# A change to a kernel

A Trainium2 kernel in raw Bass. Each change is traced through the code before it is run; then its result is given, and at the end why.

## The inputs

From the reference program:

~~~python
kernel_name = 'mk_adaln_d1_jaxref_r8_d071d9'
_drawn_inputs = setup_inputs
def setup_inputs(seed: int=0):
    np.random.seed(seed)
    _w = jnp.asarray
    def _L0_attn_setup():
        import jax, jax.numpy as jnp
        import numpy as np
        BLOCK_H = 32
        BLOCK_W = 32
        N_FEAT = 512
        K_FEAT = 512
        key = jax.random.key(seed)
        k1, k2, k3 = jax.random.split(key, 3)
        data = jax.random.normal(k1, (4, 128, K_FEAT), dtype=jnp.float32)
        weight = jax.random.normal(k2, (N_FEAT, K_FEAT), dtype=jnp.float32) * 0.02
        nb, kb = (N_FEAT // BLOCK_H, K_FEAT // BLOCK_W)
        block_pattern = jax.random.randint(k3, (nb, kb), 0, 2, dtype=jnp.int32)
        mask = jnp.repeat(jnp.repeat(block_pattern, BLOCK_H, axis=0), BLOCK_W, axis=1)
        return {'data': data, 'weight': weight, 'mask': mask}
    _L0_attn_in = _L0_attn_setup()
    def _L0_ffn_setup():
        import jax, jax.numpy as jnp
        import numpy as np
        HIDDEN = 512
        INTER = 1376
        SPARSITY = 0.5
        def _ternary_weight(key, out_dim, in_dim, sparsity):
            k_mask, k_sign = jax.random.split(key)
            nonzero = jax.random.bernoulli(k_mask, 1.0 - sparsity, (out_dim, in_dim))
            sign = jnp.where(jax.random.bernoulli(k_sign, 0.5, (out_dim, in_dim)), 1.0, -1.0)
            return (nonzero * sign).astype(jnp.float32)
        key = jax.random.key(seed)
        kx, kg, ku, kd, ksg, ksu, ksd = jax.random.split(key, 7)
        x = jax.random.normal(kx, (4, 256, HIDDEN), dtype=jnp.float32)
        Wg = _ternary_weight(kg, INTER, HIDDEN, SPARSITY)
        Wu = _ternary_weight(ku, INTER, HIDDEN, SPARSITY)
        Wd = _ternary_weight(kd, HIDDEN, INTER, SPARSITY)
        ag = jax.random.uniform(ksg, (INTER,), dtype=jnp.float32, minval=0.5, maxval=1.5) / np.sqrt(HIDDEN)
        au = jax.random.uniform(ksu, (INTER,), dtype=jnp.float32, minval=0.5, maxval=1.5) / np.sqrt(HIDDEN)
        ad = jax.random.uniform(ksd, (HIDDEN,), dtype=jnp.float32, minval=0.5, maxval=1.5) / np.sqrt(INTER)
        return {'x': x, 'Wg': Wg, 'Wu': Wu, 'Wd': Wd, 'ag': ag, 'au': au, 'ad': ad}
    _L0_ffn_in = _L0_ffn_setup()
    _L0_c = _w((lambda *s: np.random.randn(*s).astype(np.float32) * 0.05)(2, 512))
    _L0_wmod = _w((lambda *s: np.random.randn(*s).astype(np.float32) * 0.05)(512, 6 * 512) * 512 ** (-0.5))
    _d = {'L0_attn_data': _L0_attn_in['data'], 'L0_attn_weight': _L0_attn_in['weight'], 'L0_attn_mask': _L0_attn_in['mask'], 'L0_ffn_Wg': _L0_ffn_in['Wg'], 'L0_ffn_Wu': _L0_ffn_in['Wu'], 'L0_ffn_Wd': _L0_ffn_in['Wd'], 'L0_ffn_ag': _L0_ffn_in['ag'], 'L0_ffn_au': _L0_ffn_in['au'], 'L0_ffn_ad': _L0_ffn_in['ad'], 'L0_c': _L0_c, 'L0_wmod': _L0_wmod}
    _x0 = _d['L0_attn_data']
    _d['L0_attn_data'] = jax.random.normal(jax.random.fold_in(jax.random.key(seed), 1), (2, 512, 512), dtype=_x0.dtype)
    del _x0
    return _d
def setup_inputs(seed=0):
    import zlib
    import numpy as np
    out = dict(_drawn_inputs(seed))
    spreads = {}
    factors = {'L0_ffn_ag': 3.044, 'L0_ffn_au': 3.55, 'L0_ffn_ad': 3.581}
    for name, (base, spread) in spreads.items():
        noise = np.random.default_rng([zlib.crc32(name.encode()), seed]).standard_normal(out[name].shape)
        drawn = base * np.exp(spread * noise) if base else spread * noise
        out[name] = jnp.asarray(drawn.astype(out[name].dtype))
    for name, factor in factors.items():
        out[name] = (out[name] * factor).astype(out[name].dtype)
    return out
~~~

## The kernel

This version passes the check below. Parts that the changes do not touch are left out, as marked.

~~~python
from contextlib import ExitStack
import concourse.bass as bass
from concourse import mybir
F32 = mybir.dt.float32
F32R = mybir.dt.float32r
I32 = mybir.dt.int32
U16 = mybir.dt.uint16
U8 = mybir.dt.uint8
ALU = mybir.AluOpType
ACT = mybir.ActivationFunctionType
AX_X = mybir.AxisListType.X
AX_XY = mybir.AxisListType.XY
P = 128
D = 512
KT = D // P
NB = 2
TT = 4
SEQ = TT * P
F = 1376
C = -(-F // P)
FT = F - (C - 1) * P
BLK = 32
NBLK = D // BLK
EPS = 1e-5
GATE_MIN = 0.25
STEPS = NB * C
WARM_UP = 17
BY_POOL = TT
SETS = 4
SET_OF = [0, 1, 1, 2]
GATE_AT = 2 * KT
BLK_BANK = [7, 6, 7, 7]
MOST = 3 * KT
H1_CHUNK = C + -NB * KT * SEQ // (3 * D)
TURN_CHUNK = H1_CHUNK - 4
GRP = P // BLK
XN_FIRST = 2 * TT
MOVES = [(i, j) for i in range(P // BLK) for j in range(P // BLK) if i != j]
BY_SYNC = 7
LAG = 2
FIRST_ALONE = [0, 3]
HELD = 4
HALF = D // 2
SHIFT = BLK + NB
CHECKS_AT = {0: 1, 1: 1, 2: 1, 3: 1, 4: 1, 5: 1}
FLAG_VECTOR_AT = {1: 1, 6: 2}
GROUPS = [(0, 3), (3, C - HELD), (C - HELD, C)]
GROUP_OF = [g for g, (a, b) in enumerate(GROUPS) for _ in range(a, b)]
def gu_bank(s, u):
    return 3 if (s, u) == (1, 1) else (2 * s + u + 2) % 3
def adaln_block(nc, x, att_w, att_mask, cond, mod_ln1, mod_ln2, mod_gate, w_gu, w_gu_tail, w_down,
                scales, scales_tail, down_scale, out):
    with ExitStack() as ctx:
        def sb(name, shape, dt=F32):
            return ctx.enter_context(nc.sbuf_tensor(name, shape, dt))
        def sem(name):
            return ctx.enter_context(nc.semaphore(name))
        xt = sb("xt", [P, NB * TT, D])
        xn = sb("xn", [P, TT, D])
        ht = sb("ht", [P, NB, KT, 2, SEQ], F32R)
        hbuf = sb("hbuf", [P, 2, SEQ])
        awork = sb("awork", [P, KT, D])
        maskt = sb("maskt", [P, KT, D], I32)
        in_split = sb("in_split", [P, 3, 2, D], F32R)
        modw = sb("modw", [P, 3, KT, D])
        rows = sb("rows", [P, 3, P])
        wffn = sb("wffn", [P, C, 3 * D])
        whi_gu = sb("whi_gu", [P, 2, 2 * D], F32R)
        whi_dn = sb("whi_dn", [P, 3, D], F32R)
        junk = sb("junk", [P, 3 * D], U8)
        scal = sb("scal", [P, C, 2])
        adc = sb("adc", [P, KT])
        gcol = sb("gcol", [P, 2, KT, NB])
        gscr = sb("gscr", [P, 2, KT, NB])
        gfin = sb("gfin", [P, 2, BLK])
        gturn = sb("gturn", [P, 2, BLK])
        gate_line = nc.dram_tensor("gate_line", (2, NB, KT, P), F32, kind="Internal").ap()
# ... lines 78 to 99 left out
        xb0 = early[:, TT * D:2 * TT * D].rearrange("p (i n) -> p i n", n=D)
        xturn = early[:, 2 * TT * D:3 * TT * D].rearrange("p (k s) -> p k s", s=SEQ)
        xq = modw[:, 0, :, :].rearrange("p t (j k c) -> p t j k c", j=P // BLK, k=KT)
        xb = modw[:, 1, :, :].rearrange("p t (i k c) -> p t i k c", i=P // BLK, k=KT)
        h1 = wffn[:, H1_CHUNK:C, :].rearrange("p c n -> p (c n)")[:, 0:NB * KT * SEQ]\
            .rearrange("p (b k t) -> p b k t", b=NB, k=KT)
        silu_g = awork[:, 0:2, :]
        inner = awork[:, 2:4, :]
        def raw_gu(c, u, k):
            return wffn[:, c, (u * KT + k) * P:(u * KT + k + 1) * P]
        def raw_d(c):
            return wffn[:, c, 2 * D:3 * D]
        def whi_d(s):
            return ht[:, 0, 1, 0, :] if s == STEPS - 1 else whi_dn[:, s % 3, :]
        def inner_part(s, part):
            return ht[:, 0, 0, part, :] if s == STEPS - 1 else in_split[:, s % 3, part, :]
        bank = [ctx.enter_context(nc.psum_tensor(f"bank{i}", [P, D], F32)) for i in range(8)]
        d_cond = sem("d_cond")
# ... lines 118 to 122 left out
        d_gate = [sem(f"d_gate{k}") for k in range(2)]
        d_ffn = [sem(f"d_ffn{c}") for c in range(C)]
        d_small = sem("d_small")
        d_out = sem("d_out")
        zeroed = sem("zeroed")
        tail_zero = sem("tail_zero")
        ident_z = sem("ident_z")
        ident_ok = sem("ident_ok")
        consts_ok = sem("consts_ok")
        silu_c = sem("silu_c")
        rows_done = sem("rows_done")
        rows_copied = sem("rows_copied")
        cols_done = sem("cols_done")
        cols_ok = sem("cols_ok")
        modc_ok = sem("modc_ok")
        gate_s = sem("gate_s")
        gate_a = sem("gate_a")
        gate_m = sem("gate_m")
        gcol_ok = sem("gcol_ok")
        gate_done = sem("gate_done")
        gate_ok = sem("gate_ok")
        gturn_ok = sem("gturn_ok")
        d_line = [sem(f"d_line{layer}") for layer in range(2)]
        d_gate_first = sem("d_gate_first")
        d_gates = sem("d_gates")
        msum_ok = sem("msum_ok")
        blk_done = sem("blk_done")
        keep_ok = sem("keep_ok")
        masked = sem("masked")
        bn_done = sem("bn_done")
        stats_ok = sem("stats_ok")
        veps_ok = sem("veps_ok")
        rstd_ok = sem("rstd_ok")
        xn_ok = sem("xn_ok")
        xt_done = sem("xt_done")
        h_first = sem("h_first")
        h_ok = sem("h_ok")
        h_hi = sem("h_hi")
        h_lo = sem("h_lo")
        att_done = sem("att_done")
        att_read = sem("att_read")
        x1_ok = sem("x1_ok")
        d_blocks = [sem(f"d_blocks{j}") for j in range(P // BLK)]
        kept_ok = sem("kept_ok")
        d_turn = [sem(f"d_turn{j}") for j in range(GRP)]
        checked = sem("checked")
        flagv_ok = sem("flagv_ok")
        flag_done = sem("flag_done")
        flag_ok = sem("flag_ok")
        ones_r_ok = sem("ones_r_ok")
        wgu_hi = sem("wgu_hi")
        wd_hi = sem("wd_hi")
        gate_mm = sem("gate_mm")
        up_mm = sem("up_mm")
        silu_ok = sem("silu_ok")
        inner_ok = sem("inner_ok")
        in_hi = sem("in_hi")
        in_lo = sem("in_lo")
        down_mm = sem("down_mm")
        acc_mm = sem("acc_mm")
        acc_read = sem("acc_read")
        out_ok = sem("out_ok")
        out_last = sem("out_last")
        half_mm = sem("half_mm")
        half_read = sem("half_read")
        def wait_down(eng, s):
            if s % C == C - 1:
                eng.wait_ge(acc_mm, TT * (s // C + 1))
            else:
                eng.wait_ge(down_mm, s - s // C + 1)
        def move_first(eng, n):
            i, j = MOVES[n]
            eng.dma_start(xb0[BLK * j:BLK * (j + 1), i, :], xq0[BLK * i:BLK * (i + 1), j, :])\
               .then_inc(d_turn[j], 16)
        def store_gate(eng, layer):
            eng.wait_ge(gturn_ok, layer + 1)
            line = gate_line[layer].rearrange("b k i -> (b k) i")
            for g in range(GRP):
                eng.dma_start(line[:, g * BLK:(g + 1) * BLK], gturn[BLK * g:BLK * g + NB * KT, layer, :])\
                   .then_inc(d_line[layer], 16)
        block = ctx.enter_context(nc.Block())
        @block.sync
        def _(sp):
            for t in range(TT):
                sp.dma_start(xt[:, t, :], x[t * P:(t + 1) * P, :]).then_inc(d_x[t], 16)
            def load_mask(k):
                sp.dma_start(maskt[:, k, :], att_mask[k * P:(k + 1) * P, :]).then_inc(d_mask[k], 16)
            def load_ln1(k):
                sp.dma_start(modw[:, k // 2, 2 * (k % 2):2 * (k % 2) + 2, :], mod_ln1[k])\
                  .then_inc(d_ln1[k], 16)
            def load_att(k):
                sp.dma_start(awork[:, k, :], att_w[k * P:(k + 1) * P, :]).then_inc(d_att[k], 16)
            def load_x(t):
                sp.dma_start(xt[:, t, :], x[t * P:(t + 1) * P, :]).then_inc(d_x[t], 16)
# ... lines 217 to 232 left out
            sp.dma_start(modw[:, 0, 0:2, :], mod_ln2[0][:, 0:2, :]).then_inc(d_ln2[0], 16)
            sp.wait_ge(xn_ok, XN_FIRST + TT)
            for n in range(BY_SYNC):
                move_first(sp, n)
# ... lines 237 to 240 left out
            for c in range(C):
# ... lines 242 to 245 left out
                if c < C - 1:
                    sp.dma_start(wffn[:, c, 0:2 * D], w_gu[c]).then_inc(d_ffn[c], 16)
                    sp.dma_start(raw_d(c), w_down[c * P:(c + 1) * P, :]).then_inc(d_ffn[c], 16)
                else:
                    sp.wait_ge(tail_zero, 1)
                    sp.dma_start(wffn[:, c, 0:2 * D].rearrange("p (n i) -> p n i", i=P)[:, :, 0:FT],
                                 w_gu_tail).then_inc(d_ffn[c], 16)
                    sp.dma_start(wffn[0:FT, c, 2 * D:3 * D], w_down[c * P:F, :])\
                      .then_inc(d_ffn[c], 16)
            sp.wait_ge(xn_ok, XN_FIRST + 3 * TT)
            for j in range(P // BLK):
                for i in range(P // BLK):
# ... lines 258 to 270 left out
        def _(pool):
# ... lines 272 to 276 left out
            def inverse_deviation(q, half):
                two = slice(2 * half, 2 * half + 2)
                pool.wait_ge(veps_ok, 2 * q + half + 1)
                pool.tensor_tensor(rstd[:, q, two], veps[:, q, two], mhalf[:, 0:2], ALU.pow)\
                    .then_inc(rstd_ok, 1)
            def mask_weights(k):
                pool.wait_ge(d_att[k], 16)
                pool.wait_ge(keep_ok, k + 1)
                w = awork[:, k, :].rearrange("p (b i) -> p b i", i=BLK)
                pool.tensor_tensor(w, w, keep[:, k, :].unsqueeze(2).to_broadcast([P, NBLK, BLK]),
                                   ALU.mult).then_inc(masked, 1)
            def add_to_x(b, t):
                n = b * TT + t
                pool.wait_ge(att_read, n + 1)
                pool.tensor_tensor(xt[:, n, :], xt[:, n, :], xn[:, t, :], ALU.add).then_inc(x1_ok, 1)
# ... lines 292 to 299 left out
            for b in range(NB):
                for t in range(TT):
                    add_to_x(b, t)
                inverse_deviation(2 + b, 0)
                inverse_deviation(2 + b, 1)
                if b == 0:
                    pool.wait_ge(att_done, NB * TT)
                    pool.memset(wffn[:, C - 1, :], 0.0).then_inc(tail_zero, 1)
            for n in range(BY_POOL):
                pool.wait_ge(acc_read, n + 1)
                pool.tensor_tensor(xt[:, n, :], xt[:, n, :], xn[:, n % TT, :], ALU.add)\
                    .then_inc(out_ok, 1)
        @block.scalar
        def _(act):
            act.dma_start(condt[:, :, :], cond).then_inc(d_cond, 16)
            act.wait_ge(d_cond, 16)
            act.wait_ge(zeroed, 3)
            act.activation(sc[:, :, :].rearrange("p j (i m) -> p j i m", m=SHIFT)[:, :, :, 0:NB],
                           condt[:, :, :].unsqueeze(2).to_broadcast([P, KT, MOST, NB]), ACT.Silu)\
               .then_inc(silu_c, 1)
            def copy_rows(n):
                act.wait_ge(rows_done, n + 1)
                if n == 0:
                    act.wait_ge(consts_ok, 6)
                if n == 3:
                    act.wait_ge(cols_done, 1)
                act.activation(rows[:, n % 3, :], bank[2 if n == 3 else 6][:, 0:P], ACT.Identity,
                               bias=onerow[:, 0:1]).then_inc(rows_copied, 1)
            def copy_gate(n, src):
                act.wait_ge(gate_done, n + 1)
                act.wait_ge(msum_ok, KT)
                act.activation(gates[:, n, :], src[:, :], ACT.Copy).then_inc(gate_ok, 1)
            def modulate(n):
                q, k = divmod(n, KT)
                layer, b = divmod(q, NB)
                act.wait_ge(xt_done, n + 1)
                act.wait_ge(modc_ok, SETS if layer else SET_OF[k] + 1)
                if q < 2:
                    dst = h1[:, b, k, :]
                else:
                    dst = hbuf[:, n % 2, :]
                    if n >= 10:
                        act.wait_ge(h_lo, n - 9)
                src = [bank[4 + n % 2][:, :], xturn[:, k, :], bank[n % 2][:, :], xn[:, k, :]][q]
                part = slice(0, SEQ)
                if n in FIRST_ALONE:
                    part = slice(P, SEQ)
                    act.activation(dst[:, 0:P], src[:, 0:P], ACT.Identity,
                                   bias=modc[:, layer, k, 2 + b:3 + b],
                                   scale=modc[:, layer, k, b:b + 1]).then_inc(h_first, 1)
                act.activation(dst[:, part], src[:, part], ACT.Identity,
                               bias=modc[:, layer, k, 2 + b:3 + b],
                               scale=modc[:, layer, k, b:b + 1]).then_inc(h_ok, 1)
            def check_chunk(c):
                act.wait_ge(d_ffn[c], 32)
                if c == C - 1:
                    act.wait_ge(tail_zero, 1)
                if c:
                    act.wait_ge(checked, c)
                low = wffn[:, c, :].bitcast(U16).rearrange("p (n h) -> p n h", h=2)[:, :, 0]
                act.activation(junk[:, :], low, ACT.Copy, accum_out=chk[:, c:c + 1])\
                   .then_inc(checked, 1)
            def round_gu(s):
                act.wait_ge(d_ffn[s % C], 32)
                if s >= 2:
                    act.wait_ge(up_mm, s - 1)
                act.activation(whi_gu[:, s % 2, :], wffn[:, s % C, 0:2 * D], ACT.Copy)\
                   .then_inc(wgu_hi, 1)
            def round_d(s):
                if s == STEPS - 1:
                    act.wait_ge(up_mm, C)
                elif s >= 3:
                    wait_down(act, s - 3)
                act.activation(whi_d(s), raw_d(s % C), ACT.Copy).then_inc(wd_hi, 1)
            check_at = iter(range(C))
            copy_rows(0)
            modulate(0)
            copy_rows(1)
            modulate(1)
            modulate(2)
            act.wait_ge(xn_ok, XN_FIRST + TT)
            move_first(act, BY_SYNC)
            move_first(act, BY_SYNC + 1)
            move_first(act, BY_SYNC + 2)
            move_first(act, BY_SYNC + 3)
            copy_rows(2)
            move_first(act, BY_SYNC + 4)
            modulate(3)
            copy_gate(0, bank[6])
            modulate(4)
            store_gate(act, 0)
# ... lines 391 to 410 left out
            for s in range(STEPS):
# ... lines 412 to 419 left out
                if s >= 2:
                    act.wait_ge(inner_ok, s - 1)
                act.activation(silu_g[:, s % 2, :], bank[gu_bank(s, 0)][:, :], ACT.Silu,
                               scale=scal[:, s % C, 0:1]).then_inc(silu_ok, 1)
                round_d(s)
                if s > 0:
                    for _ in range(CHECKS_AT.get(s, 0)):
                        check_chunk(next(check_at))
                if 6 <= s < 10:
# ... lines 429 to 433 left out
            for i in range(2):
                cols = slice(i * HALF, (i + 1) * HALF)
                act.wait_ge(out_last, n - BY_POOL + 1 + i)
                act.dma_start(out[n * P:(n + 1) * P, cols], xt[:, n, cols]).then_inc(d_out, 16)
        @block.vector
        def _(dve):
# ... lines 440 to 444 left out
            for g in range(P // BLK):
                s = slice(g * BLK, (g + 1) * BLK)
                dve.memset(blkones[s, s], 1.0).then_inc(consts_ok, 1)
            dve.memset(onecol[:, :], 1.0).then_inc(consts_ok, 1)
# ... lines 449 to 451 left out
            def stats(q, t):
                n = q * TT + t
                if q < 2:
                    dve.wait_ge(d_x[n], 16)
                else:
                    dve.wait_ge(x1_ok, n - NB * TT + 1)
                dve.bn_stats(bns[:, q, t, :], xt[:, n % (NB * TT), :]).then_inc(bn_done, 1)
                dve.wait_ge(bn_done, n + 1)
                dve.bn_aggr(mv[:, q, t, :], bns[:, q, t, :]).then_inc(stats_ok, 1)
                if t % 2:
                    dve.wait_ge(stats_ok, n + 1)
                    dve.tensor_scalar(veps[:, q, t - 1:t + 1], mv[:, q, t - 1:t + 1, 1], EPS, None, ALU.add)\
                       .then_inc(veps_ok, 1)
            def normalise_half(half, tiles):
                cols = slice(half * HALF, (half + 1) * HALF)
                for t in tiles:
                    if half == 0 and t % 2 == 0:
                        dve.wait_ge(rstd_ok, t // 2 + 1)
                        dve.wait_ge(stats_ok, t + 2)
                    dve.tensor_scalar(xn[:, t, cols], xt[:, t, cols], mv[:, 0, t, 0:1], rstd[:, 0, t:t + 1],
                                      ALU.subtract, ALU.mult).then_inc(xn_ok, 1)
            def normalise(q, tiles=range(TT)):
                if q == 2:
                    dve.wait_ge(xt_done, TT * q)
                if q >= 2:
                    dve.wait_ge(x1_ok, TT * (q - 1))
                if q == 3:
                    dve.wait_ge(rows_done, SETS)
                for t in tiles:
                    if t % 2 == 0:
                        dve.wait_ge(rstd_ok, 2 * q + t // 2 + 1)
                        dve.wait_ge(stats_ok, TT * q + t + 2)
                    dst, src = xn[:, t, :], xt[:, q % NB * TT + t, :]
                    if q % NB == 1:
                        dst = xq[:, t, :, :, :] if q == 3 else \
                            xq0.rearrange("p j (t k c) -> p t j k c", t=TT, c=BLK)[:, t, :, :, :]
                        dst = dst.rearrange("p j k c -> p k j c")
                        src = src.rearrange("p (k j c) -> p k j c", k=KT, c=BLK)
                    dve.tensor_scalar(dst, src, mv[:, q, t, 0:1], rstd[:, q, t:t + 1],
                                      ALU.subtract, ALU.mult).then_inc(xn_ok, 1)
            def keep_in_place(j):
                own = slice(BLK * j, BLK * (j + 1))
                dve.wait_ge(xn_ok, XN_FIRST + TT)
                dve.tensor_copy(xb0[own, j, :], xq0[own, j, :]).then_inc(kept_ok, 1)
            def transpose_first(k):
                if k == 0:
                    for j in range(GRP):
                        dve.wait_ge(d_turn[j], 16 * (GRP - 1))
                    dve.wait_ge(kept_ok, GRP)
                    dve.wait_ge(xt_done, TT)
                dve.transpose(xturn[:, k, :].rearrange("p (t i c) -> p i t c", t=TT, c=BLK),
                              xb0.rearrange("p i (t k c) -> p i t k c", t=TT, c=BLK)[:, :, :, k, :])\
                   .then_inc(xt_done, 1)
            def transpose_blocks(k):
                for j in range(P // BLK):
                    dve.wait_ge(d_blocks[j], 16 * (P // BLK))
                dve.wait_ge(xt_done, 3 * TT)
                dve.transpose(xn[:, k, :].rearrange("p (t i c) -> p t i c", t=TT, c=BLK), xb[:, :, :, k, :])\
                   .then_inc(xt_done, 1)
            def sum_mask(k):
                dve.wait_ge(d_mask[k], 16)
                dve.tensor_reduce(msum[:, k, :], maskt[:, k, :].rearrange("p (b i) -> p b i", i=BLK),
                                  AX_X, ALU.add).then_inc(msum_ok, 1)
            def keep_blocks(k):
                dve.wait_ge(blk_done, k + 1)
                dve.tensor_scalar(keep[:, k, :], bank[BLK_BANK[k]][:, 0:NBLK], 0.0, None, ALU.is_gt)\
                   .then_inc(keep_ok, 1)
            def sum_columns(use, src, first, count, dst):
                dve.wait_ge(cols_done, use + 1)
                part = src[:, 0:P].rearrange("p (j r) -> p r j", r=BLK)[:, first * NB:(first + count) * NB, :]
                return dve.tensor_reduce(dst, part, AX_X, ALU.add)
            def mod_columns(n):
                if n == SETS - 1:
                    dst = modc[:, 1, :, :]
                else:
                    dst = modc[:, 0, SET_OF.index(n):SET_OF.index(n) + SET_OF.count(n), :]
                sum_columns(n, bank[3 if n == SETS - 1 else 7], 0, 2 * dst.shape[1],
                            dst.rearrange("p k v -> p (k v)")).then_inc(modc_ok, 1)
            def gate_sums(layer):
                sum_columns(SETS - 2 + layer, bank[3 if layer else 7], GATE_AT, KT,
                            colv[:, layer, :, :].rearrange("p i b -> p (i b)")).then_inc(cols_ok, 1)
            def split(n):
                b, k = divmod(n - NB * KT, KT)
                i = n - NB * KT + 1
                dve.wait_ge(h_ok, n + 1)
                dve.tensor_copy(ht[:, b, k, 0, :], hbuf[:, n % 2, :]).then_inc(h_hi, 1)
                dve.wait_ge(h_hi, i)
                dve.tensor_tensor(ht[:, b, k, 1, :], hbuf[:, n % 2, :],
                                  ht[:, b, k, 0, :].bitcast(F32), ALU.subtract).then_inc(h_lo, 1)
            def guard_gate(layer):
# ... lines 542 to 544 left out
                by_batch = gfin[:, layer, 0:NB * KT].rearrange("p (b k) -> p k b", b=NB)
                guarded = by_batch if layer == 0 else gate
                dve.tensor_scalar(half_sign, g, 0.0, 0.5, ALU.is_ge, ALU.subtract)\
                   .then_inc(gate_s, 1)
# ... lines 549 to 563 left out
            def gate_linear(b, t):
                n = b * TT + t
                dve.wait_ge(att_done, n + 1)
                dve.wait_ge(xt_done, 3 * TT if b else TT)
                if b:
                    dve.wait_ge(d_gate_first, 16)
                    dve.wait_ge(x1_ok, TT)
                else:
                    dve.wait_ge(gate_ok, 1)
                dve.scalar_tensor_tensor(xn[:, t, :], bank[4 * b + t][:, :], 2.0, gates[:, b, :],
                                         ALU.mult, ALU.mult).then_inc(att_read, 1)
            def flag_vector(g):
                a, z = GROUPS[g]
                dve.wait_ge(checked, z)
                dve.tensor_reduce(flagv[:, g:g + 1], chk[:, a:z], AX_X, ALU.max)\
                   .then_inc(flagv_ok, 1)
            def read_flag(g):
                dve.wait_ge(flag_done, g + 1)
                dve.tensor_scalar(flags[0:1, g:g + 1], bank[3][0:1, 0:1], 0.0, None, ALU.is_gt)\
                   .then_inc(flag_ok, 1)
            def ffn_inner(s):
                c = s % C
                if s == 0:
                    dve.wait_ge(d_small, 48)
                dve.wait_ge(up_mm, s + 1)
                dve.wait_ge(silu_ok, s + 1)
                if s >= 2:
                    dve.wait_ge(in_lo, s - 1)
                dve.scalar_tensor_tensor(inner[:, s % 2, :], bank[gu_bank(s, 1)][:, :],
                                         scal[:, c, 1:2], silu_g[:, s % 2, :],
                                         ALU.mult, ALU.mult).then_inc(inner_ok, 1)
                dve.wait_ge(inner_ok, s + 1)
                if 3 <= s < STEPS - 1:
                    wait_down(dve, s - 3)
                hi, lo = inner_part(s, 0), inner_part(s, 1)
                dve.tensor_copy(hi, inner[:, s % 2, :]).then_inc(in_hi, 1)
                dve.wait_ge(in_hi, s + 1)
                dve.tensor_tensor(lo, inner[:, s % 2, :], hi.bitcast(F32), ALU.subtract)\
                   .then_inc(in_lo, 1)
            def gate_ffn(b, t):
                n = b * TT + t
                dve.wait_ge(acc_mm, n + 1)
                dve.wait_ge(d_gates, 16)
                dve.wait_ge(h_ok, 4 * TT)
                if b:
                    dve.wait_ge(out_ok, TT)
                dve.scalar_tensor_tensor(xn[:, t, :], bank[4 + t][:, :], 2.0, gates[:, 2 + b, :],
                                         ALU.mult, ALU.mult).then_inc(acc_read, 1)
            for t in range(TT):
                stats(0, t)
            sum_mask(0)
            normalise_half(0, range(2))
            keep_blocks(0)
            normalise_half(0, range(2, TT))
            mod_columns(0)
            normalise_half(1, range(TT))
            sum_mask(1)
            stats(1, 0)
            mod_columns(1)
            keep_blocks(1)
            stats(1, 1)
            stats(1, 2)
            sum_mask(2)
            stats(1, 3)
            keep_blocks(2)
            normalise(1)
            for j in range(GRP):
                keep_in_place(j)
            sum_mask(3)
            keep_blocks(3)
            mod_columns(2)
            gate_sums(0)
            guard_gate(0)
            transpose_first(0)
            for t in range(TT):
                gate_linear(0, t)
            transpose_first(1)
            transpose_first(2)
            transpose_first(3)
            for t in range(TT):
                stats(2, t)
            normalise(2)
            mod_columns(3)
            gate_sums(1)
            split(8)
            split(9)
            flag_vector(0)
            split(10)
            read_flag(0)
            split(11)
# ... lines 654 to 688 left out
            n = NB * TT - 1
            for i, src in enumerate((bank[7], bank[3])):
                cols = slice(i * HALF, (i + 1) * HALF)
                dve.wait_ge(half_mm, i + 1)
                dve.scalar_tensor_tensor(xn[:, TT - 1, cols], src[:, cols], 2.0, gates[:, 3, cols],
                                         ALU.mult, ALU.mult).then_inc(half_read, 1)
                dve.wait_ge(half_read, i + 1)
# ... lines 696 to 698 left out
        def _(pe):
            def mod_rows(blocks, dst):
                for i, (at, source) in enumerate(blocks):
                    for j in range(KT):
                        last = pe.matmul(dst[BLK * j:BLK * (j + 1), 0:P], sc[:, j, at * BLK:(at + 1) * BLK],
                                         source(j), start=(i == 0), stop=(i == len(blocks) - 1))
                last.then_inc(rows_done, 1)
            def ln1_block(k, v):
                m = modw[:, k // 2, 2 * (k % 2):2 * (k % 2) + 2, :].rearrange("p a n -> p (a n)")
                return lambda j: m[:, (2 * j + v) * P:(2 * j + v + 1) * P]
            def modw_block(slot, i):
                return lambda j: modw[:, slot, j, i * P:(i + 1) * P]
            def rows_first():
                pe.wait_ge(silu_c, 1)
                pe.wait_ge(d_ln1[0], 16)
                mod_rows([(v, ln1_block(0, v)) for v in range(2)], bank[6])
            def rows_second():
                pe.wait_ge(d_ln1[1], 16)
                pe.wait_ge(d_ln1[2], 16)
                pe.wait_ge(rows_copied, 1)
                mod_rows([(2 * k + v, ln1_block(k + 1, v)) for k in range(2) for v in range(2)], bank[6])
            def rows_third():
                pe.wait_ge(d_ln1[3], 16)
                pe.wait_ge(d_gate[0], 16)
                pe.wait_ge(rows_copied, 2)
                pe.wait_ge(keep_ok, 2)
                mod_rows([(v, ln1_block(3, v)) for v in range(2)] +
                         [(GATE_AT + i, modw_block(2, i)) for i in range(KT)], bank[6])
            def rows_last():
                pe.wait_ge(d_ln2[0], 32)
                pe.wait_ge(d_ln2[1], 16)
                pe.wait_ge(d_gate[1], 16)
                pe.wait_ge(att_read, 3)
                mod_rows([(KT * slot + i, modw_block(slot, i)) for slot in range(3) for i in range(KT)], bank[2])
            def columns(n):
                pe.wait_ge(rows_copied, n + 1)
                if n == SETS - 1:
                    pe.wait_ge(att_read, 4)
                else:
                    pe.wait_ge(keep_ok, [1, 1, KT][n])
                    if n:
                        pe.wait_ge(modc_ok, n)
                dst = bank[3 if n == SETS - 1 else 7]
                pe.transpose(dst[:, 0:P], rows[:, n % 3, :], ident[:, :]).then_inc(cols_done, 1)
            def mask_blocks(k):
                pe.wait_ge(msum_ok, k + 1)
                pe.wait_ge(consts_ok, 6)
                if k == 1:
                    pe.wait_ge(rows_copied, 2)
                elif k:
                    pe.wait_ge(keep_ok, k)
                    pe.wait_ge(modc_ok, 2)
                pe.matmul(bank[BLK_BANK[k]][:, 0:NBLK], blkones[:, :], msum[:, k, :], start=True, stop=True)\
                  .then_inc(blk_done, 1)
            def transposes(n, tiles=range(TT)):
                q, k = divmod(n, KT)
                dst = bank[4 + n % 2] if q == 0 else bank[n % 2]
                if k == 0:
                    pe.wait_ge(xn_ok, XN_FIRST + TT * q if q else tiles[-1] + 1)
                elif n == 1:
                    pe.wait_ge(xn_ok, TT)
                if n == 2:
                    pe.wait_ge(xn_ok, XN_FIRST)
                if q == 2 and k < 2:
                    pe.wait_ge(att_read, k + 1)
                elif n >= 2:
                    pe.wait_ge(h_ok, n - 1)
                for t in tiles:
                    last = pe.transpose(dst[:, t * P:(t + 1) * P], xn[:, t, k * P:(k + 1) * P],
                                        ident[:, :])
                if TT - 1 in tiles:
                    last.then_inc(xt_done, 1)
            def linear(b, k, t):
                alone = TT * b + k in FIRST_ALONE
                if t == 0 and alone:
                    pe.wait_ge(h_first, FIRST_ALONE.index(k) + 1)
                if t == (1 if alone else 0):
                    pe.wait_ge(h_ok, TT * b + k + 1)
                if t == 0:
                    if b == 0:
                        pe.wait_ge(masked, k + 1)
                if b == 1 and k == 0:
                    if t < 2:
                        pe.wait_ge(h_ok, 3 + t)
                    if t == 2:
                        pe.wait_ge(gate_ok, 1)
                last = pe.matmul(bank[4 * b + t][:, :], h1[:, b, k, t * P:(t + 1) * P],
                                 awork[:, k, :], start=(k == 0), stop=(k == KT - 1))
                if k == KT - 1:
                    last.then_inc(att_done, 1)
            def flag_sum(g):
                pe.wait_ge(flagv_ok, g + 1)
                if g == 0:
                    pe.matmul(bank[3][0:1, 0:1], flagv[:, 0:1].bitcast(F32), onecol[:, 0:1],
                              start=True, stop=True).then_inc(flag_done, 1)
                    return
                if g == 1:
                    pe.wait_ge(ones_r_ok, 1)
                    pe.wait_ge(inner_ok, 2)
                pe.matmul(bank[3][0:1, 0:2], flagv[:, g:g + 1], onecol_r[:, :], start=True, stop=True)\
                  .then_inc(flag_done, 1)
            general = []
            def load_flag(g):
                pe.wait_ge(flag_ok, g + 1)
                general.append(pe.value_load(flags[0:1, g:g + 1], min_val=0, max_val=1))
            def gate_up_product(s, u, k, part, native):
                b, c = divmod(s, C)
                w = whi_gu[:, s % 2, (u * KT + k) * P:(u * KT + k + 1) * P]
                h = ht[:, b, k, part, :]
                if native:
                    w, h = raw_gu(c, u, k), h.bitcast(F32)
                return pe.matmul(bank[gu_bank(s, u)][:, :], w, h, start=(k == 0 and part == 0),
                                 stop=(k == KT - 1 and part == 1))
            def gate_up_first():
                pe.wait_ge(wgu_hi, 1)
                pe.wait_ge(modc_ok, SETS)
                pe.wait_ge(h_ok, 11)
                def products(native):
                    for k in range(KT):
                        for part in range(2):
                            pe.wait_ge(h_lo if part else h_hi, k + 1)
                            for u in range(2):
                                last = gate_up_product(0, u, k, part, native)
                                if k == KT - 1 and part == 1:
                                    last.then_inc(up_mm if u else gate_mm, 1)
                with pe.If(general[0]):
                    products(True)
                with pe.Else():
                    products(False)
            def gate_up(s):
                b, c = divmod(s, C)
                pe.wait_ge(wgu_hi, s + 1)
                def products(native):
                    for u, done in ((0, gate_mm), (1, up_mm)):
                        if u == 1 and s > 1:
                            pe.wait_ge(silu_ok, s)
                        for k in range(KT):
                            if c == 0 and u == 0:
                                pe.wait_ge(h_lo, TT * b + k + 1)
                            for part in range(2):
                                last = gate_up_product(s, u, k, part, native)
                        last.then_inc(done, 1)
                if s == 1:
                    pe.wait_ge(h_ok, 12)
                else:
                    pe.wait_ge(inner_ok, s - 1)
                with pe.If(general[GROUP_OF[c]]):
# ... lines 846 to 848 left out
            def down_half(s, i, native):
                c = s % C
                cols = slice(i * HALF, (i + 1) * HALF)
                for part in range(2):
                    h = inner_part(s, part)[:, (TT - 1) * P:TT * P]
                    w = whi_d(s)
                    if native:
                        h, w = h.bitcast(F32), raw_d(c)
                    last = pe.matmul(bank[7 if i == 0 else 3][:, cols], h, w[:, cols],
                                     start=(c == 0 and part == 0), stop=(c == C - 1 and part == 1))
                if c == C - 1:
                    last.then_inc(half_mm, 1)
                elif i == 1 and s < STEPS - HELD:
                    last.then_inc(down_mm, 1)
            def down_product(s, t, native):
                b, c = divmod(s, C)
                for part in range(2):
                    h = inner_part(s, part)[:, t * P:(t + 1) * P]
                    w = whi_d(s)
                    if native:
                        h, w = h.bitcast(F32), raw_d(c)
                    last = pe.matmul(bank[4 + t][:, :], h, w, start=(c == 0 and part == 0),
                                     stop=(c == C - 1 and part == 1))
                if c == C - 1:
                    last.then_inc(acc_mm, 1)
                elif t == TT - 1:
                    last.then_inc(down_mm, 1)
            def down(s):
                b, c = divmod(s, C)
                pe.wait_ge(in_lo, s + 1)
                pe.wait_ge(wd_hi, s + 1)
                if c == 0:
                    if b == 0:
                        pe.wait_ge(att_read, 2 * TT)
                    else:
                        pe.wait_ge(acc_read, TT)
                        pe.wait_ge(h_ok, 4 * TT)
                def products(native):
                    for t in range(TT - b):
                        down_product(s, t, native)
                    if b == 1:
                        for i in range(2):
                            down_half(s, i, native)
                with pe.If(general[GROUP_OF[c]]):
                    products(True)
                with pe.Else():
                    products(False)
            def down_last():
                o, p, a, z = range(STEPS - HELD, STEPS)
                pe.wait_ge(in_lo, a + 1)
                pe.wait_ge(wd_hi, a + 1)
                def products(native):
                    for s in (o, p, a):
                        down_product(s, 0, native)
                    for s in (o, p):
                        down_product(s, 1, native)
                    pe.wait_ge(in_lo, z + 1)
                    pe.wait_ge(wd_hi, z + 1)
                    down_product(z, 0, native)
                    for s in (a, z):
                        down_product(s, 1, native)
                    for s in (o, p, a, z):
                        down_product(s, 2, native)
                    for i in range(2):
                        for s in (o, p, a, z):
                            down_half(s, i, native)
                with pe.If(general[-1]):
                    products(True)
                with pe.Else():
                    products(False)
            def gate_first():
                pe.wait_ge(gate_m, 1)
                for k in range(KT):
                    last = pe.transpose(bank[6][:, k * P:(k + 1) * P],
                                        gfin[:, 0, k:k + 1].to_broadcast([P, P]), ident[:, :])
                last.then_inc(gate_done, 1)
            pe.wait_ge(ident_ok, 1)
            for _ in range(WARM_UP):
                pe.matmul(bank[0][:, 0:P], ident[:, :], ident[:, :], start=True, stop=True)
            mask_blocks(0)
            rows_first()
            transposes(0, (0, 1))
            columns(0)
            transposes(0, (2, 3))
            transposes(1)
            between = {
                (0, 0): [rows_second],
                (0, 1): [lambda: columns(1), lambda: mask_blocks(1)],
                (0, 2): [lambda: transposes(2)],
                (1, 1): [lambda: mask_blocks(2), lambda: transposes(3)],
                (2, 1): [rows_third, lambda: mask_blocks(3)],
                (2, 2): [lambda: columns(2)],
                (3, 0): [gate_first],
            }
            for k in range(KT):
                for t in range(TT):
                    linear(0, k, t)
                    for more in between.get((k, t), []):
                        more()
            for k in range(KT):
                for t in range(TT):
                    linear(1, k, t)
                    if (k, t) == (1, 1):
                        rows_last()
                    if (k, t) == (1, 3):
                        columns(SETS - 1)
                    if (k, t) == (2, 0):
                        transposes(8)
                        transposes(9)
                    if (k, t) == (2, 2):
                        transposes(10)
                    if (k, t) == (2, 3):
                        transposes(11)
                    if (k, t) == (3, 0):
                        pe.wait_ge(modc_ok, SETS)
                        flag_sum(0)
                    if (k, t) == (3, 3):
                        load_flag(0)
            for s in range(STEPS):
                for g in range(1, len(GROUPS)):
                    if s == GROUPS[g][0]:
                        load_flag(g)
                if s == 0:
                    gate_up_first()
                else:
                    gate_up(s)
                for g in range(1, len(GROUPS)):
# ... lines 976 to 980 left out
def kernel(L0_attn_data, L0_attn_weight, L0_attn_mask, L0_ffn_Wg, L0_ffn_Wu, L0_ffn_Wd, L0_ffn_ag,
# ... lines 982 to 985 left out
    def c_(a):
        return np.ascontiguousarray(a)
# ... lines 988 to 991 left out
    def ln_weights(scale, shift):
        w = wmod[:, :, [scale, shift], :].reshape(KT, P, 2, KT, P)
        return w.transpose(3, 1, 0, 2, 4)
# ... lines 995 to 999 left out
    arrays = {
        "x": c_(x.reshape(NB * SEQ, D)),
        "att_w": c_(np.asarray(L0_attn_weight).T),
        "att_mask": c_(np.asarray(L0_attn_mask).T),
# ... lines 1004 to 1015 left out
    args = [nc.dram_tensor(f"in_{name}", a.shape, mybir.dt.from_np(a.dtype), kind="ExternalInput").ap()
            for name, a in arrays.items()]
    args.append(nc.dram_tensor("out_0", (NB * SEQ, D), F32, kind="ExternalOutput").ap())
# ... lines 1019 to 1022 left out
~~~

## The check

Each version is built for the chip and then run in the instruction-level simulator with its race detector on. The run must end, and the outputs must be finite and agree with the reference within bounds. A version can fail by a data race, a semaphore race, a deadlock, NaN or inf, wrong values, a read of memory that it has not written, or a refusal by the build. The simulator fills memory that was never written with NaN and refuses most reads of bytes that still belong to an earlier tile. The race detector takes semaphore waits and drains, with what follows from them, as order. Queue order serves between TensorE's matmuls and transposes, except in the row-tile case below; on another engine it does not order a compute instruction's write after an earlier compute instruction's read, whatever the distance. It also counts as data races, when nothing orders them, two engines on one PSUM bank and 32-partition quadrant, reads included; two matmuls from different row tiles of one tiling mode into one bank and quadrant; and two Pool instructions in which different Q7 cores both read or both write the same 16 partitions, the cores being counted from each operand's start partition. A wait on an engine's compute instruction covers its earlier compute instructions. Most reads of SBUF or PSUM bytes last written under another tensor's name are refused, padding included.

## Change 1, to the kernel above

~~~diff
--- before.py
+++ after.py
@@ -38,7 +38,7 @@
 MOVES = [(i, j) for i in range(P // BLK) for j in range(P // BLK) if i != j]
 BY_SYNC = 7
 LAG = 2
-FIRST_ALONE = [0, 3]
+FIRST_ALONE = {0: 2, 3: 1}
 HELD = 4
 HALF = D // 2
 SHIFT = BLK + NB
@@ -155,6 +155,7 @@
         rstd_ok = sem("rstd_ok")
         xn_ok = sem("xn_ok")
         xt_done = sem("xt_done")
+        first_turned = sem("first_turned")
         h_first = sem("h_first")
         h_ok = sem("h_ok")
         h_hi = sem("h_hi")
@@ -332,8 +333,9 @@
             def modulate(n):
                 q, k = divmod(n, KT)
                 layer, b = divmod(q, NB)
-                act.wait_ge(xt_done, n + 1)
                 act.wait_ge(modc_ok, SETS if layer else SET_OF[k] + 1)
+                if n not in FIRST_ALONE:
+                    act.wait_ge(xt_done, n + 1)
                 if q < 2:
                     dst = h1[:, b, k, :]
                 else:
@@ -343,10 +345,13 @@
                 src = [bank[4 + n % 2][:, :], xturn[:, k, :], bank[n % 2][:, :], xn[:, k, :]][q]
                 part = slice(0, SEQ)
                 if n in FIRST_ALONE:
-                    part = slice(P, SEQ)
-                    act.activation(dst[:, 0:P], src[:, 0:P], ACT.Identity,
+                    own = FIRST_ALONE[n] * P
+                    part = slice(own, SEQ)
+                    act.wait_ge(first_turned, list(FIRST_ALONE).index(n) + 1)
+                    act.activation(dst[:, 0:own], src[:, 0:own], ACT.Identity,
                                    bias=modc[:, layer, k, 2 + b:3 + b],
                                    scale=modc[:, layer, k, b:b + 1]).then_inc(h_first, 1)
+                    act.wait_ge(xt_done, n + 1)
                 act.activation(dst[:, part], src[:, part], ACT.Identity,
                                bias=modc[:, layer, k, 2 + b:3 + b],
                                scale=modc[:, layer, k, b:b + 1]).then_inc(h_ok, 1)
@@ -614,8 +619,8 @@
             sum_mask(0)
             normalise_half(0, range(2))
             keep_blocks(0)
+            mod_columns(0)
             normalise_half(0, range(2, TT))
-            mod_columns(0)
             normalise_half(1, range(TT))
             sum_mask(1)
             stats(1, 0)
@@ -755,8 +760,6 @@
                 dst = bank[4 + n % 2] if q == 0 else bank[n % 2]
                 if k == 0:
                     pe.wait_ge(xn_ok, XN_FIRST + TT * q if q else tiles[-1] + 1)
-                elif n == 1:
-                    pe.wait_ge(xn_ok, TT)
                 if n == 2:
                     pe.wait_ge(xn_ok, XN_FIRST)
                 if q == 2 and k < 2:
@@ -766,13 +769,15 @@
                 for t in tiles:
                     last = pe.transpose(dst[:, t * P:(t + 1) * P], xn[:, t, k * P:(k + 1) * P],
                                         ident[:, :])
+                    if (n, t) in ((0, 1), (3, 0)):
+                        last.then_inc(first_turned, 1)
                 if TT - 1 in tiles:
                     last.then_inc(xt_done, 1)
             def linear(b, k, t):
-                alone = TT * b + k in FIRST_ALONE
+                alone = FIRST_ALONE.get(TT * b + k, 0)
                 if t == 0 and alone:
-                    pe.wait_ge(h_first, FIRST_ALONE.index(k) + 1)
-                if t == (1 if alone else 0):
+                    pe.wait_ge(h_first, list(FIRST_ALONE).index(k) + 1)
+                if t == alone:
                     pe.wait_ge(h_ok, TT * b + k + 1)
                 if t == 0:
                     if b == 0:
@@ -925,14 +930,13 @@
             pe.wait_ge(ident_ok, 1)
             for _ in range(WARM_UP):
                 pe.matmul(bank[0][:, 0:P], ident[:, :], ident[:, :], start=True, stop=True)
+            rows_first()
             mask_blocks(0)
-            rows_first()
             transposes(0, (0, 1))
             columns(0)
             transposes(0, (2, 3))
-            transposes(1)
             between = {
-                (0, 0): [rows_second],
+                (0, 0): [lambda: transposes(1), rows_second],
                 (0, 1): [lambda: columns(1), lambda: mask_blocks(1)],
                 (0, 2): [lambda: transposes(2)],
                 (1, 1): [lambda: mask_blocks(2), lambda: transposes(3)],
~~~

### Trace

1. The diff, in order.
   - `FIRST_ALONE` becomes `{0: 2, 3: 1}`, tiles modulated ahead for n = 0 and n = 3.
   - New semaphore `first_turned`.
   - `modulate`: the `xt_done` wait moves behind the early part for n in {0, 3}. The early part reads `src[:, 0:own]` after a `first_turned` wait (bank4 for n = 0, xturn/bank5 to be settled below for n = 3).
   - DVE: `mod_columns(0)` moves ahead of `normalise_half(0, range(2, TT))` (bank7, `modc`, `xn`).
   - `transposes`: the n == 1 wait on `xn_ok` goes; an increment of `first_turned` is added at (0, 1) and (3, 0).
   - `linear`: `alone` becomes a tile count.
   - PE order: `rows_first` before `mask_blocks(0)` (banks 6, 7); `transposes(1)` moves after `linear(0, 0, 0)` (bank5, bank0).

2. `first_turned` counts. Increments come from `transposes(0, (0, 1))` at t = 1, giving 1, and from `transposes(3)` at t = 0, giving 2. No other (n, t) matches: `transposes(0, (2, 3))` has t = 2, 3. ACT waits `list(FIRST_ALONE).index(n) + 1`, which is 1 for n = 0 and 2 for n = 3. Both increments come from PE in program order, and matmuls complete in order by the Trainium skill's TensorE page, so the values are unambiguous. At (0, 1) and (3, 0) `last` is not the `TT - 1` tile, so no instruction takes two increments.

3. Removed wait for n = 1. `transposes(1)` reads `xn[:, t, 128:256]`, which lies in half 0 (columns 0 to 255). `normalise_half(0, ...)` gives `xn_ok` 1 to 4. `transposes(0, (2, 3))` waits `tiles[-1] + 1` = 4 earlier on the same engine. That wait covers all four half-0 tiles, so the removed wait on TT = 4 was redundant. For n = 2, `xn_ok` >= 8 remains.

4. `linear`. For b = 0, k = 0: `alone` = 2; t = 0 waits `h_first` >= 1, t = 2 waits `h_ok` >= 1. Tiles 0 and 1 read `h1[:, 0, 0, 0:256]`, exactly what the early activation writes (own = 256). For k = 3: `alone` = 1, `h_first` >= 2, then `h_ok` >= 4 at t = 1, and own = 128. For k = 1 and 2, `alone` = 0 and `h_ok` is awaited at t = 0. For b = 1 the keys 4 to 7 are absent, so the wait falls at t = 0. The reads have their writers.

5. Could the new orders deadlock? PE: `rows_first` needs `silu_c` and `d_ln1[0]`; `mask_blocks(0)` needs `msum_ok` 1; `transposes(0, (0, 1))` needs `xn_ok` 2; `columns(0)` needs `rows_copied` 1 and `keep_ok` 1. DVE: `sum_mask(0)`, two half tiles, `keep_blocks(0)` (needs `blk_done` 1), then `mod_columns(0)` (needs `cols_done` 1). Everything PE needs up to `columns(0)` lies before `mod_columns(0)` on DVE. `rows_copied` 1 comes from `copy_rows(0)`, first in the printed ACT sequence ahead of `modulate(0)`. `modulate(0)` then needs `modc_ok` 1 and `first_turned` 1, and its second part needs `xt_done` 1 from tiles 2 and 3, which need `xn_ok` 4 from DVE. No cycle.

6. Moved `transposes(1)`. `linear(0, 0, 0)` needs `h_first` 1, `masked` 1 and writes bank0; neither needs `transposes(1)`. ACT's next, `copy_rows(1)`, needs `rows_second`, which follows `transposes(1)` in the (0, 0) list. `modulate(1)` needs `xt_done` 2, already issued. `rows_second` needs `rows_copied` 1. This closes. The swap of `rows_first` and `mask_blocks(0)` touches bank6 and bank7 separately, and `columns(0)` enters bank7 only after `keep_ok` 1.

7. PSUM banks around the early read for n = 0. ACT reads `bank[4][:, 0:256]` on all 128 partitions. PE writes `bank[4]` columns 256 to 511 in `transposes(0, (2, 3))`. Same bank, same four quadrants; disjoint columns do not help, since the Trainium skill's PSUM page says any two different engines on one bank and quadrant collide, even at disjoint columns. Is there an order?
   - ACT before PE: PE's waits after `columns(0)` are only `xn_ok` >= 4. That count comes from DVE, whose chain behind it is `mod_columns(0)` (waits `cols_done`), `rstd_ok`, `stats_ok`. None waits on `h_first` or `h_ok`. So nothing holds PE behind the early ACT read.
   - PE before ACT: the early activation waits `modc_ok` >= 1 and `first_turned` >= 1. `modc_ok` 1 follows `columns(0)`, which PE issued before tiles 2 and 3, and `first_turned` 1 comes from tile 1. Neither covers tiles 2 and 3; `xt_done` >= 1, which does, is now awaited only after the read.
   
   The DVE reorder even puts both sides behind the same event: `mod_columns(0)` releases ACT, and `normalise_half` of tiles 2 and 3 right after it releases PE. The pair is unordered both ways.

8. The case n = 3. `divmod(3, 4)` gives q = 0, so `src` is `bank[4 + 1]`, bank5; the xturn option of step 1 does not apply. `first_turned` 2 is raised by tile 0 of `transposes(3)`. PE goes straight on to tiles 1, 2, 3 in bank5 with no wait, while ACT may read `bank[5][:, 0:128]`. ACT's other wait, `modc_ok` >= `SET_OF[3] + 1` = 3, needs `cols_done` 3 from `columns(2)`, which PE issues at (2, 2), later than `transposes(3)` at (1, 1). `mod_columns(2)` waits that transpose, and a wait on PE covers its earlier instructions, so tiles 1 to 3 are complete by then. This second place is ordered, through the modulation columns.

9. Could the same argument rescue n = 0? It needs `columns(n)` to come after the last tile. Here `columns(0)` sits between `transposes(0, (0, 1))` and `transposes(0, (2, 3))`, so it covers only tiles 0 and 1. In the earlier code the full `xt_done` >= 1 wait preceded the read. Step 7 stands.

10. Weighing. Counts, operands, data content and progress all hold; the n = 3 early read is ordered by `modc_ok` 3. The one fault is on bank4: ScalarE's read of columns 0 to 255 and TensorE's transposes of tiles 2 and 3 have no wait between them in either direction, a bank and quadrant conflict that the detector counts as a data race. It needs no special timing to be unordered and comes early in the run. The forecast is a data race.

Verdict before the run: it fails with a data race (chance of passing: 3 in 100).

### Result

The version failed with a data race.

~~~text
PsumBankConflict: PSUM bank conflict (core 0): PE WRITE(bank4) and the earlier Activation READ(bank4) both use PSUM bank 4, partitions 0-31, and nothing orders them: the earlier instruction is Activation instruction #4 and engine PE is only synchronized with Activation instructions through #3.
Prior Instruction I-219 : ACT Activation wait:S[first_turned]>=1 out=[dt.float32@wffn_set+12288:[[16896, 128], [1, 256]]] in=[dt.float32@bank4_set:[[512, 128], [1, 256]], dt.float32@modc_set+2:[[32, 128], [1, 1]], dt.float32@modc_set:[[32, 128], [1, 1]], 0] func=ActivationFunctionType.Identity  update:S[h_first]++1
Current Instruction I-1097 :  PE Matmult wait:S[xn_ok]>=4 out=[dt.float32@bank4_set+256:[[512, 128], [1, 128]]] in=[dt.float32@ident_set:[[128, 128], [1, 128]], dt.float32@xn_set+1024:[[2048, 128], [1, 128]]] start_tensor_calc=True stop_tensor_calc=True is_transpose=True tile_size=(128, 128) tile_position=(0, 0) 
~~~

## Trying a fix

Step 7 found this: Activation I-219, waiting `first_turned` >= 1, reads bank4 columns 0 to 255, and PE I-1097, waiting `xn_ok` >= 4, writes from 256. PE needs a wait on that read, which `h_first` 1 signals; step 8 shows n = 3 ordered.

~~~diff
--- before.py
+++ after.py
@@ -935,4 +935,5 @@
             transposes(0, (0, 1))
             columns(0)
+            pe.wait_ge(h_first, 1)
             transposes(0, (2, 3))
             between = {
~~~

PE now writes tiles 2 and 3 only after the early read has finished, so bank4 is ordered. The new risk is a deadlock: `h_first` 1 needs `first_turned` 1 and `modc_ok` 1, which rest on tiles 0 and 1 and on `columns(0)`, all issued before the wait. No count changes. The second `h_first` increment follows the first on ScalarE, so the wait is unambiguous. A fault hidden behind the first remains possible in left-out lines. Chance of passing: 93 in 100.

The patched version passed the check.

The run confirms that `pe.wait_ge(h_first, 1)` orders the bank 4 pair and causes no deadlock; the patched version was not run on a chip. It cures the fault and keeps the two-tile early read, but gives up the overlap of that read with the transposes of tiles 2 and 3. Tiles 0 and 1, and the early read with them, could instead go to bank 5, next written by `transposes(1)`, after `linear(0, 0, 0)` has waited for `h_first`; that was not run.

## Why change 1 failed

The deciding rule is on the Trainium skill's PSUM page: two engines on one bank and quadrant at the same time collide, at disjoint columns too. That page reports `PSUM_COLLISION` and wrong reads measured on trn2, so on a chip the early read can return wrong data when the accesses overlap.

Before the change, `act.wait_ge(xt_done, n + 1)` stood before both parts of `modulate(0)`, so all four transposes came before either read.

The trace in hindsight. The forecast was right, and step 7 decided it; step 9 explained why `columns(0)` cannot order tiles 2 and 3. Step 7 rested in part on left-out lines, since the Pool calls that raise `rstd_ok` are not printed; the message confirms that they add no order.

The failing run stopped before it could test step 8. The patched version does: it keeps the early read in bank 5 behind `first_turned` 2 and `modc_ok` 3, and passes. Steps 3, 5 and 6, on the removed wait and the new PE order, also agree with the patched version, which keeps both.

To carry over. When a consumer on another engine is let in after part of a PSUM bank is filled, check that the producer's remaining writes into that bank and quadrant are ordered with the early read, or go to another bank or quadrant; disjoint columns are not enough.
